# Forward pass of a convolution, attention and mixture-of-experts image network

A Trainium2 kernel in raw Bass, and a series of changes to it. Each change is traced through the code, then its result is given.

The kernel runs a chain of stages on one core: norm, qkv, attention, pooling, routed experts, linear attention, experts again, and an output transpose. Each stage opens a Block; among the stages, Sync loads or stores data, PE multiplies into PSUM banks, Scalar and Vector evacuate and combine, and Pool prepares weights or low-order remainders. The expert stage walks Q = 16 chunks of E = 16 experts, the first and last chunk written out and the middle ones in a hardware loop, with two-slot PSUM banks and small rotating SBUF buffers. Within a stage, order between engines comes from counting semaphores: each producer raises one, and each consumer waits for the count that belongs to its expert or chunk. PE runs LEAD experts ahead of its own down projection, and waits, on reader counts or on later counts that imply them, protect the slots that are reused.

## The inputs

The reference program's inputs, by name, type and shape:

~~~text
x: float32 [32, 64, 16, 16]
L0_conv_W: float32 [64, 4]
L0_conv_b: float32 [64]
L1_conv_Wq: float32 [64, 64]
L1_conv_bq: float32 [64]
L1_conv_Wkv: float32 [128, 64]
L1_conv_bkv: float32 [128]
L1_conv_Wproj: float32 [64, 64]
L1_conv_bproj: float32 [64]
L1_conv_dwc_w: float32 [8, 1, 5, 5]
L1_conv_dwc_b: float32 [8]
L1_conv_scale_param: float32 [1, 1, 64]
L2_attn_fc_w: float32 [64, 64]
L2_attn_fc_b: float32 [64]
L2_attn_score_w: float32 [64]
L2_ffn_gate_w: float32 [64, 16]
L2_ffn_gate_b: float32 [16]
L2_ffn_w1: float32 [16, 64, 128]
L2_ffn_w2: float32 [16, 64, 128]
L2_ffn_w3: float32 [16, 128, 64]
L3_attn_qkv_w: float32 [64, 1024]
L3_attn_qkv_b: float32 [1024]
L3_attn_lunchbox: float32 [64, 32]
L3_attn_proj_w: float32 [512, 64]
L3_attn_proj_b: float32 [64]
L3_ffn_gate_w: float32 [64, 16]
L3_ffn_gate_b: float32 [16]
L3_ffn_w1: float32 [16, 64, 128]
L3_ffn_w2: float32 [16, 64, 128]
L3_ffn_w3: float32 [16, 128, 64]
~~~

## The kernel

This version passes the check below. Parts that the changes do not touch are left out, as marked.

~~~python
from contextlib import ExitStack
import numpy as np
import concourse.bass as bass
from concourse import mybir
F32 = mybir.dt.float32
F32R = mybir.dt.float32r
ALU = mybir.AluOpType
ACT = mybir.ActivationFunctionType
AX = mybir.AxisListType
B, C, HH, WW = 32, 64, 16, 16
N = HH * WW
P = 128
Q = B // 2
NT = Q * 2 * 2
NH, HD = 8, C // 8
KS = 5
E, HID = 16, 128
H3 = 8
G = 4
QG = Q // G
BANK = 512
BIG = 1e38
def counter(eng, sem):
    n = [0]
    def then(ins):
        n[0] += 1
        ins.then_inc(sem, 1)
        eng.wait_ge(sem, n[0])
    return then
def bcast(ap, shape):
    return ap.to_broadcast(shape)
def stage_norm(nc, sem, A, K, Xc, xn, wqkv, wproj, T):
    with ExitStack() as st:
        def sb(name, shape, dt=F32):
            return st.enter_context(nc.sbuf_tensor(name, shape, dt))
        ps = st.enter_context(nc.psum_tensor("n_ps", [P, 8, BANK], F32))
# ... lines 37 to 60 left out
        with nc.Block() as block:
            @block.sync
            def _(sp):
                for g in range(G):
                    sp.dma_start(Xc[:, g * QG:(g + 1) * QG, :], x_v[:, g * QG:(g + 1) * QG, :]).then_inc(x_in[g], 16)
            @block.gpsimd
            def _(pool):
                pool.memset(wqkv[:], 0.0).then_inc(zeroed, 1)
                pool.memset(wproj[:], 0.0).then_inc(zeroed, 1)
            @block.scalar
            def _(act):
                act.dma_start(pos[:], A["k_pos"]).then_inc(small, 16)
                act.dma_start(posw[0:4, :], A["L0_conv_W"].rearrange("c k -> k c"), allow_slow_non_contiguous=True).then_inc(small, 16)
                act.dma_start(posw[4:5, :], A["L0_conv_b"].rearrange("(a c) -> a c", a=1)).then_inc(small, 16)
                act.dma_start(pairs[:], A["k_pairs"]).then_inc(big_w, 16)
# ... lines 76 to 81 left out
                act.dma_start(taps[:], A["L1_conv_dwc_w"].rearrange("d a y x -> (a y x) d"),
                              allow_slow_non_contiguous=True).then_inc(big_w, 16)
                act.dma_start(selx[:], A["k_selx"]).then_inc(big_w, 16)
                act.dma_start(sely[:], A["k_sely"]).then_inc(big_w, 16)
# ... lines 86 to 95 left out
            def _(pe):
                pe.wait_ge(small, 48)
                for j in range(4):
                    ins = pe.matmul(ps[:, 0, j * C:(j + 1) * C], pos[:, j, :], posw[:], start=True, stop=True)
                ins.then_inc(pe_ready, 1)
                pe.wait_ge(big_w, 16 * 13)
                pe.transpose(ps[:, 1, 0:P], w1[:].rearrange("p a c -> p (a c)"), K["ident"][:])
                pe.transpose(ps[:, 1, P:2 * P], w2[:].rearrange("p a c -> p (a c)"), K["ident"][:]).then_inc(wt_ready, 1)
                for ix in range(WW):
                    ins = pe.matmul(ps[0:KS * WW, 2, ix * 8:ix * 8 + 8], selx[:, ix, :], taps[:], start=True, stop=True)
                ins.then_inc(rowk_ps, 1)
                pe.wait_ge(mv_ready, 1)
                pe.matmul(ps[:, 3, 0:2 * Q], pairs[:], mv[:].rearrange("p q k -> p (q k)"),
                          start=True, stop=True).then_inc(gm_ready, 1)
                pe.wait_ge(rowk_sb, 1)
                for k in range(8):
                    pj, i4 = k // 4, (k % 4) * 4
                    if k >= 2:
                        pe.wait_ge(band_sb, k - 1)
                    for u in range(4):
                        s0 = (HH - 1 - (i4 + u)) * 8
                        ins = pe.matmul(ps[:, 4 + k % 2, u * P:(u + 1) * P], sely[:, pj, s0:s0 + P],
                                        rowk[:].rearrange("k d a b -> k (d a b)"), start=True, stop=True)
                    ins.then_inc(band_ps, 1)
            @block.vector
# ... lines 121 to 155 left out
def stage_qkv(nc, sem, A, xn, wqkv, QKf, V):
    with ExitStack() as st:
        def sb(name, shape, dt=F32):
            return st.enter_context(nc.sbuf_tensor(name, shape, dt))
        ps = st.enter_context(nc.psum_tensor("q_ps", [P, 4, BANK], F32))
        QK = sb("q_qk", [P, Q, 2, 4 * C])
        S = sb("q_sq", [P, Q, 2, 4 * C])
# ... lines 163 to 174 left out
        with nc.Block() as block:
            @block.sync
            def _(sp):
                for k, src in enumerate((A["L1_conv_bq"][0:C], A["L1_conv_bkv"][0:C], A["L1_conv_bkv"][C:2 * C])):
                    sp.dma_start(bias[:, k, :], src.rearrange("(a c) -> a c", a=1).to_broadcast([P, C])).then_inc(loaded, 16)
                sp.dma_start(sp_[:, 0, :], A["L1_conv_scale_param"].rearrange("a b c -> (a b) c").to_broadcast([P, C])
                             ).then_inc(loaded, 16)
            @block.tensor
            def _(pe):
                for i in range(2 * Q):
                    if i >= 4:
                        pe.wait_ge(evac, i - 3)
                    pe.matmul(ps[:, i % 4, 0:6 * C], xn[:, i // 2, i % 2:N:2],
                              wqkv[:].rearrange("p k b c -> p (k b c)"), start=True, stop=True).then_inc(mm, 1)
            @block.scalar
            def _(act):
                act.wait_ge(exp_in, 1)
                act.activation(sp_[:, 2, :], sp_[:, 1, :], ACT.Exp).then_inc(exp_out, 1)
                act.wait_ge(ln_in, 1)
                act.activation(sp_[:, 5, :], sp_[:, 3, :], ACT.Ln).then_inc(ln_out, 1)
                for g in range(G):
                    act.wait_ge(scaled, g + 1)
                    act.activation(part(S, g), part(QK, g), ACT.Square).then_inc(squared, 1)
                for g in range(G):
                    act.wait_ge(cubed, g + 1)
                    act.activation(part(S, g), part(QKf, g), ACT.Square).then_inc(sixth, 1)
                act.wait_ge(norms, 1)
                act.activation(n2[:], n2[:], ACT.Sqrt)
                act.activation(n6[:], n6[:], ACT.Sqrt).then_inc(roots, 1)
# ... lines 204 to 254 left out
def stage_attend(nc, sem, A, K, Xc, QKf, V, T, wproj, X):
    with ExitStack() as st:
        def sb(name, shape, dt=F32):
            return st.enter_context(nc.sbuf_tensor(name, shape, dt))
        ps = st.enter_context(nc.psum_tensor("a_ps", [P, 8, BANK], F32))
        FM = sb("a_fm", [P, Q, 2, 2 * C])
        QT = sb("a_qt", [P, Q, 2, P])
        mask = sb("a_mask", [P, P])
        BD = sb("a_bd", [P, Q, 2, P])
# ... lines 264 to 272 left out
        with nc.Block() as block:
            @block.sync
            def _(sp):
                sp.dma_start(mask[:], A["k_mask"]).then_inc(loaded, 16)
                db = A["L1_conv_dwc_b"].rearrange("(d a) -> d a", a=1)
                for r in range(2 * NH):
                    sp.dma_start(dwb[r * HD:(r + 1) * HD, :], db).then_inc(loaded, 16)
                for b2 in range(2):
                    sp.dma_start(bp[:, b2, :], A["L1_conv_bproj"].rearrange("(a c) -> a c", a=1).to_broadcast([P, C])
                                 ).then_inc(loaded, 16)
            @block.tensor
            def _(pe):
# ... lines 285 to 311 left out
                def numden(q):
# ... lines 313 to 318 left out
                    for k in range(2):
                        ins = pe.matmul(ps[:, q % 2, k * N:(k + 1) * N], BD[:, q, k, :],
                                        QT[:, q].rearrange("p a n -> p (a n)"), start=True, stop=True)
                    ins.then_inc(nd_mm, 1)
                    for par in range(2):
                        ins = pe.transpose(ps[:, 2 + q % 2, par * P:(par + 1) * P], FM[:, q, par, :], K["ident"][:])
                    ins.then_inc(fm_mm, 1)
                def project(q):
# ... lines 327 to 329 left out
                    for par in range(2):
                        o = ps[:, 6 + q % 2, par * P:(par + 1) * P]
                        pe.matmul(o, oT[:, q % 2, par * P:(par + 1) * P], wproj[:].rearrange("p b c -> p (b c)"),
                                  start=True, stop=False)
                        ins = pe.matmul(o, Xc[:, q, par:N:2], K["ident"][:], start=False, stop=True)
                    ins.then_inc(pr_mm, 1)
                numden(0)
# ... lines 337 to 341 left out
            def _(act):
                for q in range(Q):
                    d, pi = q // 2, q % 2
                    act.wait_ge(conv_mm, q + 1)
                    act.copy(FM[:, :, pi, d:2 * C:HD], ps[:, q % 2, 0:B * NH].rearrange("p (q h) -> p q h", q=Q)
                             ).then_inc(conv_ev, 1)
                    if q % 2 == 1:
                        k = q // 2
                        act.wait_ge(qt_mm, k + 1)
                        act.copy(QT[:, 2 * k:2 * k + 2].rearrange("p a b n -> p (a b n)"), ps[:, 2 + k % 2, :]
                                 ).then_inc(qt_ev, 1)
# ... lines 353 to 383 left out
class LayerNorm:
    def __init__(self, nc, sem, st, tag, X, out, done):
        self.X, self.out, self.done = X, out, done
        self.xm = st.enter_context(nc.sbuf_tensor(tag + "xm", [P, Q, 2, 2 * C], F32))
        self.sq = st.enter_context(nc.sbuf_tensor(tag + "sq", [P, Q, 2, 2 * C], F32))
        self.s1 = st.enter_context(nc.sbuf_tensor(tag + "s1", [P, NT], F32))
        self.r = st.enter_context(nc.sbuf_tensor(tag + "r", [P, NT], F32))
# ... lines 391 to 421 left out
    def out(g):
        ln, k = ln_of(), NT // G
        return [(ln.rows(ln.xm if xn is None else xn, g), ln.rows(ln.xm, g), ln.r[:, g * k:(g + 1) * k].unsqueeze(2).to_broadcast([P, k, C]))]
    return out
def stage_pool(nc, sem, A, K, X):
    with ExitStack() as st:
        def sb(name, shape, dt=F32):
            return st.enter_context(nc.sbuf_tensor(name, shape, dt))
        ps = st.enter_context(nc.psum_tensor("p_ps", [P, 8, BANK], F32))
        H = sb("p_h", [P, Q, 2, 2 * C])
        HT = sb("p_ht", [P, Q * 2, P])
        QT = sb("p_qt", [P, Q * 2, P])
        AE = sb("p_ae", [P, 2, C * B])
        BH = sb("p_bh", [P, 2, C * B])
# ... lines 436 to 447 left out
        normed, ht_mm, ht_ev, w_mm, w_ev, fc_mm, tanh_done, e_mm = (
            sem("p_" + n) for n in ("normed", "htm", "hte", "wm", "we", "fc", "tanh", "em"))
        exp_in, exp_out, a_ready, spread = (sem("p_" + n) for n in ("xi", "xo", "ar", "sp"))
        ln = LayerNorm(nc, sem, st, "p_", X, plain_norm_out(lambda: ln, H), normed)
        def by_batch(t, par):
            return t[:, :, par, :].rearrange("p q (b c) -> p c q b", b=2)
        with nc.Block() as block:
            @block.sync
            def _(sp):
                for k in range(2):
                    sp.dma_start(wf[:, k, :], A["L2_attn_fc_w"]).then_inc(loaded, 16)
                    sp.dma_start(fb[k * C:(k + 1) * C, :], A["L2_attn_fc_b"].rearrange("(c a) -> c a", a=1)
                                 ).then_inc(loaded, 16)
                sp.wait_ge(zeroed, 1)
                for k in range(2):
                    sp.dma_start(sw[k * C:(k + 1) * C, k:k + 1], A["L2_attn_score_w"].rearrange("(c a) -> c a", a=1)
                                 ).then_inc(loaded, 16)
            @block.gpsimd
            def _(pool):
                pool.memset(sw[:], 0.0).then_inc(zeroed, 1)
                pool.memset(wbd[:], 0.0).then_inc(zeroed, 1)
            @block.tensor
            def _(pe):
                pe.wait_ge(loaded, 96)
                pe.transpose(ps[:, 7, 0:C], wf[:].rearrange("p a c -> p (a c)"), K["ident"][0:C, 0:C]).then_inc(w_mm, 1)
                for k in range(Q // 2):
                    pe.wait_ge(normed, k * 2 // QG + 1)
                    if k >= 2:
                        pe.wait_ge(ht_ev, k - 1)
                    for u in range(4):
                        ins = pe.transpose(ps[:, k % 2, u * P:(u + 1) * P], H[:, 2 * k + u // 2, u % 2, :], K["ident"][:])
                    ins.then_inc(ht_mm, 1)
                pe.wait_ge(w_ev, 2)
                for k in range(Q // 2):
                    pe.wait_ge(ht_ev, k + 1)
                    if k >= 2:
                        pe.wait_ge(tanh_done, k - 1)
                    pe.matmul(ps[:, 2 + k % 2, :], wbd[:].rearrange("p b c -> p (b c)"),
                              HT[:, 4 * k:4 * k + 4].rearrange("p a n -> p (a n)"), start=True, stop=True
                              ).then_inc(fc_mm, 1)
                for k in range(2 * Q):
                    pe.wait_ge(tanh_done, k // 4 + 1)
                    ins = pe.matmul(ps[:, 4, 2 * k:2 * k + 2], QT[:, k, :], sw[:], start=True, stop=True)
                ins.then_inc(e_mm, 1)
            @block.scalar
            def _(act):
                ln.scalar(act)
                for k in range(Q // 2):
                    act.wait_ge(ht_mm, k + 1)
                    act.copy(HT[:, 4 * k:4 * k + 4].rearrange("p a n -> p (a n)"), ps[:, k % 2, :]).then_inc(ht_ev, 1)
                for k in range(Q // 2):
                    act.wait_ge(fc_mm, k + 1)
                    act.activation(QT[:, 4 * k:4 * k + 4].rearrange("p a n -> p (a n)"), ps[:, 2 + k % 2, :],
                                   ACT.Tanh, bias=fb[:]).then_inc(tanh_done, 1)
                act.wait_ge(exp_in, 2)
                act.activation(ex[:], dd[:], ACT.Exp).then_inc(exp_out, 1)
                act.wait_ge(a_ready, 1)
                for par in range(2):
                    act.copy(AE[:, par].rearrange("p (c b) -> p c b", b=B),
                             co[:, par, 0:1, :].to_broadcast([P, C, B])).then_inc(spread, 1)
            @block.vector
            def _(dve):
# ... lines 510 to 540 left out
                for par in range(2):
                    dve.wait_ge(spread, par + 1)
                    ins = dve.tensor_tensor_scan(BH[:, par], AE[:, par], BH[:, par], 0.0, ALU.mult, ALU.add)
                then(ins)
# ... lines 545 to 547 left out
def stage_route(nc, sem, A, K, X, L, XS, DT, W1, W2, W3, tag):
    with ExitStack() as st:
        def sb(name, shape, dt=F32):
            return st.enter_context(nc.sbuf_tensor(tag + name, shape, dt))
        ps = st.enter_context(nc.psum_tensor(tag + "r_ps", [P, 8, BANK], F32))
        HL = sb("hl", [P, 2, QG * 4, 2, C], F32R)
# ... lines 554 to 560 left out
        DD = sb("dd", [P, NT, 2, E], F32R)
# ... lines 562 to 566 left out
        TG = QG * 4
        with nc.Block() as block:
            @block.sync
            def _(sp):
                for k in range(2):
                    sp.dma_start(gw[k * C:(k + 1) * C, :], A[L + "_gate_w"]).then_inc(g_loaded, 16)
                sp.dma_start(gb[:], A[L + "_gate_b"].rearrange("(a c) -> a c", a=1).to_broadcast([P, E])).then_inc(g_loaded, 16)
                for n, w in enumerate(("_w1", "_w2")):
                    if n:
                        sp.wait_ge(raw_free, n)
                    for k in range(2):
                        sp.dma_start(raw[k * C:(k + 1) * C], A[L + w].rearrange("e d h -> d e h")).then_inc(w_loaded, 16)
                sp.wait_ge(raw_free, 2)
                sp.dma_start(raw[:].rearrange("p e h -> p (e h)")[:, 0:E * C].rearrange("p (e c) -> p e c", c=C),
                             A[L + "_w3"].rearrange("e h o -> h e o")).then_inc(w_loaded, 16)
            @block.gpsimd
            def _(pool):
                then = counter(pool, own_p)
                pool.memset(DT[:].bitcast(F32), 0.0).then_inc(zeroed, 1)
                for n, W in enumerate((W1, W2)):
                    pool.wait_ge(w_loaded, 32 * (n + 1))
                    then(pool.tensor_copy(W[:, 0], raw[:]))
                    pool.tensor_tensor(W[:, 1], raw[:], W[:, 0].bitcast(F32), ALU.subtract).then_inc(raw_free, 1)
                pool.wait_ge(w_loaded, 80)
                r3 = raw[:].rearrange("p e h -> p (e h)")[:, 0:E * C].rearrange("p (e c) -> p e c", c=C)
                then(pool.tensor_copy(W3[:, :, 0, :], r3))
                pool.tensor_tensor(W3[:, :, 1, :], r3, W3[:, :, 0, :].bitcast(F32), ALU.subtract)
            @block.tensor
            def _(pe):
# ... lines 596 to 606 left out
                for t in range(NT):
                    if t % 4 == 0:
                        pe.wait_ge(tr_ev, t // 4 + 1)
                    ins = pe.matmul(ps[:, 2 + t // 32, (t % 32) * E:(t % 32) * E + E], XS[:, t, :].bitcast(F32), gw[:],
                                    start=True, stop=True)
                ins.then_inc(lg_mm, 1)
                pe.wait_ge(dd_done, 2)
# ... lines 614 to 620 left out
            def _(act):
# ... lines 622 to 636 left out
                for k in range(4):
                    act.wait_ge(dt_mm, k + 1)
                    act.wait_ge(zeroed, 1)
                    for u in range(4):
                        act.copy(DT[0:32, 16 * k + u:16 * (k + 1):4, :],
                                 ps[32 * u:32 * u + 32, 4 + k, :].rearrange("p (c n) -> p c n", n=P)).then_inc(dt_ev, 1)
            @block.vector
            def _(dve):
                then = counter(dve, own_v)
                ln.vector(dve, then)
                for g in range(G):
                    dve.wait_ge(hi, g + 1)
                    dve.tensor_tensor(HL[:, g % 2, :, 1, :], ln.rows(xn, g), HL[:, g % 2, :, 0, :].bitcast(F32),
                                      ALU.subtract).then_inc(hl, 1)
                full = [P, NT, E]
                def wide(k):
                    return mx[:, k].unsqueeze(2).to_broadcast(full)
                iota = K["iota"][:].unsqueeze(1).to_broadcast(full)
                dve.wait_ge(lg_mm, 1)
                for k in range(2):
                    ins = dve.tensor_tensor(lg[:, 32 * k:32 * k + 32, :], ps[:, 2 + k, :].rearrange("p (t e) -> p t e", e=E),
                                            gb[:].unsqueeze(1).to_broadcast([P, 32, E]), ALU.add)
                then(ins)
                for k, one in ((0, one1), (1, key)):
                    then(dve.tensor_reduce(mx[:, k], lg[:], AX.X, ALU.max))
                    then(dve.tensor_tensor(key[:], lg[:], wide(k), ALU.is_equal))
                    then(dve.scalar_tensor_tensor(out=key[:], in0=key[:], scalar=-64.0, in1=iota,
                                                  op0=ALU.mult, op1=ALU.add))
                    then(dve.tensor_reduce(mx[:, 5], key[:], AX.X, ALU.min))
                    then(dve.tensor_tensor(one[:], key[:], wide(5), ALU.is_equal))
                    if k == 0:
                        then(dve.scalar_tensor_tensor(out=lg[:], in0=one1[:], scalar=-BIG, in1=lg[:],
                                                      op0=ALU.mult, op1=ALU.add))
                dve.tensor_tensor(mx[:, 2], mx[:, 1], mx[:, 0], ALU.subtract).then_inc(exp_in, 1)
                dve.wait_ge(exp_out, 1)
                then(dve.tensor_scalar(mx[:, 4], mx[:, 3], 1.0, None, ALU.add))
                then(dve.reciprocal(mx[:, 4], mx[:, 4]))
                then(dve.tensor_tensor(mx[:, 5], mx[:, 3], mx[:, 4], ALU.mult))
                dve.tensor_tensor(one1[:], one1[:], wide(4), ALU.mult)
                then(dve.tensor_tensor(key[:], key[:], wide(5), ALU.mult))
                then(dve.tensor_tensor(lg[:], one1[:], key[:], ALU.add))
                dve.tensor_copy(DD[:, :, 0, :], lg[:]).then_inc(dd_done, 1)
                dve.wait_ge(dd_done, 1)
                dve.tensor_tensor(DD[:, :, 1, :], lg[:], DD[:, :, 0, :].bitcast(F32), ALU.subtract).then_inc(dd_done, 1)
def stage_experts(nc, sem, K, X, XS, DT, W1, W2, W3, tag):
    LEAD = 4
    NB = 4
    TOK = 4 * P
    with ExitStack() as st:
        def sb(name, shape, dt=F32):
            return st.enter_context(nc.sbuf_tensor(tag + name, shape, dt))
        def pb(name, shape):
            return st.enter_context(nc.psum_tensor(tag + name, shape, F32))
        h1, h2, share = pb("h1", [P, 2, BANK]), pb("h2", [P, 2, BANK]), pb("sh", [P, 2, BANK])
        acc, back = pb("acc", [P, BANK]), pb("back", [P, BANK])
        gate = sb("gate", [P, 2, TOK])
        prod = sb("prod", [P, 2, TOK])
        hid = sb("hid", [P, NB, TOK])
        hid_hi = sb("hidh", [P, NB, TOK], F32R)
        hid_lo = sb("hidl", [P, NB, TOK], F32R)
        outT = sb("outT", [P, TOK])
        h1_done, h2_done, share_done, acc_done, back_done = (sem(tag + n) for n in ("ph1", "ph2", "psh", "pac", "pbk"))
        w3_done = sem(tag + "pw3")
        silu_done, hi_done, outT_done, prod_done, hid_done, lo_done = (
            sem(tag + n) for n in ("asi", "ahi", "aot", "vpr", "vhi", "plo"))
        def chunks(eng, body):
            body(0, True, False)
            with eng.Fori(1, Q - 1) as q:
                body(q, False, False)
            body(Q - 1, False, True)
        with nc.Block() as block:
            @block.tensor
            def _(pe):
                def up(q, e, fresh):
                    u = q * E + e
                    x = XS[:, bass.ts(q, 4), :].rearrange("p t n -> p (t n)")
                    d = DT[:, bass.ts(q, 4), :].rearrange("p t n -> p (t n)")
                    if not fresh:
                        pe.wait_ge(silu_done, u - 1)
                    pe.matmul(h1[:, e % 2], W1[:, 0, e], x, start=True, stop=False)
                    pe.matmul(h1[:, e % 2], W1[:, 1, e], x, start=False, stop=True).then_inc(h1_done, 1)
                    if not fresh:
                        pe.wait_ge(prod_done, u - 1)
                    pe.matmul(h2[:, e % 2], W2[:, 0, e], x, start=True, stop=False)
                    pe.matmul(h2[:, e % 2], W2[:, 1, e], x, start=False, stop=True).then_inc(h2_done, 1)
                    if not fresh:
                        pe.wait_ge(hid_done, u - 1)
                    pe.matmul(share[:, e % 2], K["pick"][:, e, :], d, start=True, stop=True).then_inc(share_done, 1)
                def down(q, e, first):
                    u = q * E + e
                    if e == 0 and not first:
                        pe.wait_ge(outT_done, q)
                    pe.wait_ge(hi_done, u + 1)
                    pe.matmul(acc[:], W3[:, e].rearrange("p a c -> p (a c)"), hid_hi[:, e % NB], start=(e == 0), stop=False)
                    pe.wait_ge(lo_done, u + 1)
                    pe.matmul(acc[:], W3[:, e].rearrange("p a c -> p (a c)"), hid_lo[:, e % NB], start=False,
                              stop=(e == E - 1)).then_inc(w3_done, 1)
                def turn(q):
                    pe.wait_ge(outT_done, q + 1)
                    for t in range(4):
                        ins = pe.matmul(back[:, t * C:(t + 1) * C], outT[:, t * P:(t + 1) * P], K["fold"][:],
                                        start=True, stop=True)
                    ins.then_inc(back_done, 1)
                def body(q, first, last):
                    for e in range(E):
                        if e + LEAD < E:
                            up(q, e + LEAD, False)
                        elif not last:
                            up(q + 1, e + LEAD - E, False)
                        down(q, e, first)
                        if e == 2 and not first:
                            turn(q - 1)
                for e in range(LEAD):
                    up(0, e, e < 2)
                chunks(pe, body)
                turn(Q - 1)
            @block.scalar
            def _(act):
                def silu(q, e, fresh):
                    u = q * E + e
                    act.wait_ge(h1_done, u + 1)
                    if not fresh:
                        act.wait_ge(prod_done, u - 1)
                    act.activation(gate[:, e % 2], h1[:, e % 2], ACT.Silu).then_inc(silu_done, 1)
                def high(q, e, fresh):
                    u = q * E + e
                    act.wait_ge(hid_done, u + 1)
                    if not fresh:
                        act.wait_ge(w3_done, u + 1 - NB)
                    act.copy(hid_hi[:, e % NB], hid[:, e % NB]).then_inc(hi_done, 1)
                def body(q, first, last):
                    for e in range(E):
                        if e + 1 < E:
                            silu(q, e + 1, first and e + 1 < 2)
                        elif not last:
                            silu(q + 1, 0, False)
                        high(q, e, first and e < NB)
                        if e == 1 and not first:
                            out(q - 1)
                def out(q):
                    act.wait_ge(w3_done, (q + 1) * E)
                    act.copy(outT[:], acc[:]).then_inc(outT_done, 1)
                silu(0, 0, True)
                chunks(act, body)
                out(Q - 1)
            @block.vector
            def _(dve):
                def product(q, e, fresh):
                    u = q * E + e
                    dve.wait_ge(silu_done, u + 1)
                    dve.wait_ge(h2_done, u + 1)
                    if not fresh:
                        dve.wait_ge(hid_done, u - 1)
                    dve.tensor_tensor(prod[:, e % 2], gate[:, e % 2], h2[:, e % 2], ALU.mult).then_inc(prod_done, 1)
                def shared(q, e, fresh):
                    u = q * E + e
                    dve.wait_ge(prod_done, u + 1)
                    dve.wait_ge(share_done, u + 1)
                    if not fresh:
                        dve.wait_ge(lo_done, u + 1 - NB)
                    dve.tensor_tensor(hid[:, e % NB], prod[:, e % 2], share[:, e % 2], ALU.mult).then_inc(hid_done, 1)
                def residual(q):
                    dve.wait_ge(back_done, q + 1)
                    x = X[:, bass.ts(q, 1)].rearrange("p q a c -> p (q a c)")
                    dve.tensor_tensor(x, x, back[:, 0:4 * C], ALU.add)
                def body(q, first, last):
                    for e in range(E):
                        if e + 1 < E:
                            product(q, e + 1, first and e + 1 < 2)
                        elif not last:
                            product(q + 1, 0, False)
                        shared(q, e, first and e < NB)
                        if e == 5 and not first:
                            residual(q - 1)
                product(0, 0, True)
                chunks(dve, body)
                residual(Q - 1)
            @block.gpsimd
            def _(pool):
                def low(q, e, fresh):
                    u = q * E + e
                    pool.wait_ge(hi_done, u + 1)
                    if not fresh:
                        pool.wait_ge(w3_done, u + 1 - NB)
                    pool.tensor_tensor(hid_lo[:, e % NB], hid[:, e % NB], hid_hi[:, e % NB].bitcast(F32),
                                       ALU.subtract).then_inc(lo_done, 1)
                def body(q, first, last):
                    for e in range(E):
                        low(q, e, first and e < NB)
                chunks(pool, body)
def stage_linear(nc, sem, A, K, X):
    SCALE = 1.0 / 8.0
    BC = 4
    NC3 = B // BC
    with ExitStack() as st:
        def sb(name, shape, dt=F32):
            return st.enter_context(nc.sbuf_tensor("l_" + name, shape, dt))
        ps = st.enter_context(nc.psum_tensor("l_ps", [P, 8, BANK], F32))
        xn = sb("xn", [P, B, 2, C])
        xT = sb("xT", [P, B, P])
        sx = sb("sx", [P, B])
        wraw = sb("wraw", [P, 2 * H3, C])
        wv = sb("wv", [P, H3, 2, C])
        wq = sb("wq", [P, H3, 2, C])
        pw = sb("pw", [P, 4, C])
        pbias = sb("pbias", [C, 1])
        bq = sb("bq", [P, H3])
        bv = sb("bv", [P, H3])
        lb = sb("lb", [P, 32])
        ls = sb("ls", [P, 1])
        gain = sb("gain", [P, H3, B])
        vg = sb("vg", [P, 2, H3, BC * P])
        oT = sb("oT", [C, 2, BC, 2, H3, 16])
        loaded, own_v, own_p, normed, zeroed, w_ready = (sem("l_" + n) for n in ("ld", "ov", "op", "nm", "z", "wr"))
        xt_mm, xt_ev, g_mm, g_ready, sx_ready = (sem("l_" + n) for n in ("xm", "xe", "gm", "gr", "sx"))
        v_mm, v_ev, o_mm, o_ev, t_mm, t_ev = (sem("l_" + n) for n in ("vm", "ve", "om", "oe", "tm", "te"))
        def out(g):
            k = NT // G
            pairs = []
            for par in range(2):
                src = ln.xm[:, g * QG:(g + 1) * QG, par, :].rearrange("p q (b c) -> p q b c", b=2)
                dst = xn[:, g * 2 * QG:(g + 1) * 2 * QG, par, :].rearrange("p (q b) c -> p q b c", b=2)
                r = ln.r[:, g * k:(g + 1) * k].rearrange("p (q a b) -> p q a b", a=2, b=2)[:, :, par, :]
                pairs.append((dst, src, r.unsqueeze(3).to_broadcast([P, QG, 2, C])))
            return pairs
        ln = LayerNorm(nc, sem, st, "l_", X, out, normed)
        with nc.Block() as block:
            @block.sync
            def _(sp):
                for k in range(2):
                    rows = slice(k * C, (k + 1) * C)
                    sp.dma_start(wraw[rows].rearrange("p a c -> p (a c)"), A["L3_attn_qkv_w"]).then_inc(loaded, 16)
                    bias = A["L3_attn_qkv_b"].rearrange("(s h d) -> s d h", s=2, d=C)
                    sp.dma_start(bq[rows], bias[0], allow_slow_non_contiguous=True).then_inc(loaded, 16)
                    sp.dma_start(bv[rows], bias[1], allow_slow_non_contiguous=True).then_inc(loaded, 16)
                    sp.dma_start(lb[rows], A["L3_attn_lunchbox"]).then_inc(loaded, 16)
                sp.dma_start(pw[:], A["L3_attn_proj_w"].rearrange("(j p) o -> p j o", p=P)).then_inc(loaded, 16)
                sp.dma_start(pbias[:], A["L3_attn_proj_b"].rearrange("(o a) -> o a", a=1)).then_inc(loaded, 16)
            @block.gpsimd
            def _(pool):
                then = counter(pool, own_p)
                then(pool.memset(wv[:], 0.0))
                pool.wait_ge(loaded, 160)
                for k in range(2):
                    rows = slice(k * C, (k + 1) * C)
                    pool.tensor_copy(wv[rows, :, k, :], wraw[rows, H3:2 * H3, :]).then_inc(w_ready, 1)
                pool.wait_ge(w_ready, 2)
                pool.tensor_copy(wq[:], wraw[:, 0:H3, :].unsqueeze(2).to_broadcast([P, H3, 2, C])).then_inc(w_ready, 1)
            @block.tensor
            def _(pe):
                for k in range(NC3):
                    pe.wait_ge(normed, k // 2 + 1)
                    if k >= 2:
                        pe.wait_ge(xt_ev, k - 1)
                    for u in range(4):
                        ins = pe.transpose(ps[:, k % 2, u * P:(u + 1) * P],
                                           xn[:, 4 * k + u].rearrange("p a c -> p (a c)"), K["ident"][:])
                    ins.then_inc(xt_mm, 1)
                pe.wait_ge(w_ready, 3)
                pe.wait_ge(sx_ready, 1)
                for h in range(H3):
                    ins = pe.matmul(ps[:, 2, h * B:(h + 1) * B], wq[:, h].rearrange("p a c -> p (a c)"), sx[:],
                                    start=True, stop=True)
                ins.then_inc(g_mm, 1)
                def values(k):
                    for h in range(H3):
                        n = k * H3 + h
                        if n >= 2:
                            pe.wait_ge(v_ev, n - 1)
                        else:
                            pe.wait_ge(xt_ev, NC3)
                        pe.matmul(ps[:, n % 2, :], wv[:, h].rearrange("p a c -> p (a c)"),
                                  xT[:, BC * k:BC * (k + 1)].rearrange("p b n -> p (b n)"), start=True, stop=True
                                  ).then_inc(v_mm, 1)
                def project(k):
                    v = vg[:, k % 2].rearrange("p h n -> p (h n)")
                    pe.wait_ge(v_ev, (k + 1) * H3)
                    if k >= 2:
                        pe.wait_ge(o_ev, 4 * (k - 1))
                    for half in range(2):
                        o = ps[0:C, 3 + 2 * (k % 2) + half, :]
                        for jj in range(4):
                            ins = pe.matmul(o, pw[:, jj, :], v[:, half * 2048 + jj:(half + 1) * 2048:4],
                                            start=(jj == 0), stop=(jj == 3))
                        ins.then_inc(o_mm, 1)
                def turn(k):
                    pe.wait_ge(o_ev, 4 * (k + 1))
                    if k >= 1:
                        pe.wait_ge(t_ev, 2 * k)
                    for b in range(BC):
                        for par in range(2):
                            ins = pe.transpose(ps[:, 7, (2 * b + par) * C:(2 * b + par + 1) * C],
                                               oT[:, k % 2, b, par].rearrange("p h m -> p (h m)"), K["ident"][0:C, 0:C])
                    ins.then_inc(t_mm, 1)
                values(0)
                for k in range(NC3):
# ... lines 933 to 935 left out
                    if k >= 1:
                        turn(k - 1)
                turn(NC3 - 1)
            @block.scalar
            def _(act):
                ln.scalar(act)
                for k in range(NC3):
                    act.wait_ge(xt_mm, k + 1)
                    act.copy(xT[:, 4 * k:4 * k + 4].rearrange("p b n -> p (b n)"), ps[:, k % 2, :]).then_inc(xt_ev, 1)
                for k in range(NC3):
                    for half in range(2):
                        act.wait_ge(o_mm, 2 * k + half + 1)
                        if k >= 2:
                            act.wait_ge(t_mm, k - 1)
                        src = ps[0:C, 3 + 2 * (k % 2) + half, :].rearrange("p (h b m a) -> p a h b m", h=4, b=BC, a=2)
                        for par in range(2):
                            act.activation(oT[:, k % 2, :, par, 4 * half:4 * half + 4, :].rearrange("p b h m -> p h b m"),
                                           src[:, par], ACT.Identity, bias=pbias[:]).then_inc(o_ev, 1)
# ... lines 954 to 967 left out
                def residual(k):
                    dve.wait_ge(t_mm, k + 1)
                    for u in range(2):
                        x = X[:, 2 * k + u].rearrange("p a (b c) -> p a b c", b=2)
                        t = ps[:, 7, u * 4 * C:(u + 1) * 4 * C].rearrange("p (b a c) -> p a b c", b=2, a=2)
                        dve.tensor_tensor(x, x, t, ALU.add).then_inc(t_ev, 1)
# ... lines 974 to 988 left out
def stage_out(nc, sem, K, X, out):
    with ExitStack() as st:
        ps = st.enter_context(nc.psum_tensor("o_ps", [P, 4, BANK], F32))
        Y = st.enter_context(nc.sbuf_tensor("o_y", [P, Q, N], F32))
        mm, ev, stored = sem("o_mm"), sem("o_ev"), sem("o_st")
        out_v = out.rearrange("(q b) c y w -> (b c) q (y w)", b=2)
        with nc.Block() as block:
            @block.tensor
            def _(pe):
                for k in range(Q // 2):
                    if k >= 4:
                        pe.wait_ge(ev, k - 3)
                    for u in range(4):
                        ins = pe.transpose(ps[:, k % 4, u * P:(u + 1) * P], X[:, 2 * k + u // 2, u % 2, :], K["ident"][:])
                    ins.then_inc(mm, 1)
            def move(eng, copy, k):
                eng.wait_ge(mm, k + 1)
                copy(Y[:, 2 * k:2 * k + 2].rearrange("p q (n a) -> p q a n", a=2),
                     ps[:, k % 4, :].rearrange("p (q a n) -> p q a n", q=2, a=2)).then_inc(ev, 1)
            @block.vector
            def _(dve):
                for k in range(Q // 2):
                    move(dve, dve.tensor_copy, k)
            @block.sync
            def _(sp):
                for g in range(G):
                    sp.wait_ge(ev, 2 * (g + 1))
                    sp.dma_start(out_v[:, g * QG:(g + 1) * QG, :], Y[:, g * QG:(g + 1) * QG, :]).then_inc(stored, 16)
                sp.wait_ge(stored, 16 * G)
def stage_constants(nc, sem, A, K):
    with ExitStack() as st:
        raw = st.enter_context(nc.sbuf_tensor("c_raw", [P, E, P], F32))
        loaded = sem("c_loaded")
        with nc.Block() as block:
            @block.sync
            def _(sp):
                sp.dma_start(raw[:], A["k_pick"]).then_inc(loaded, 16)
                sp.dma_start(K["fold"][:], A["k_fold"]).then_inc(loaded, 16)
                sp.dma_start(K["iota"][:], A["k_iota"]).then_inc(loaded, 16)
            @block.gpsimd
            def _(pool):
                pool.wait_ge(loaded, 48)
                pool.tensor_copy(K["pick"][:], raw[:])
def build(nc, A, out):
    with ExitStack() as ctx:
        def sb(name, shape, dt=F32):
            return ctx.enter_context(nc.sbuf_tensor(name, shape, dt))
        def sem(name):
            return ctx.enter_context(nc.semaphore(name))
        X = sb("X", [P, Q, 2, 2 * C])
        K = {"ident": sb("ident", [P, P])}
        with ExitStack() as st:
            def tmp(name, shape, dt=F32):
                return st.enter_context(nc.sbuf_tensor(name, shape, dt))
            Xc = tmp("Xc", [P, Q, N])
            wproj = tmp("wproj", [P, 2, C])
            T = tmp("T", [P, 2, 2 * HD, P])
            V = tmp("V", [P, Q, 2, 2 * C + 4])
            QKf = tmp("QKf", [P, Q, 2, 4 * C])
            with nc.sbuf_tensor("xn0", [P, Q, N], F32) as xn, nc.sbuf_tensor("wqkv", [P, 3, 2, C], F32) as wqkv:
# ... lines 1049 to 1056 left out
        for L in ("L2_ffn", "L3_ffn"):
            with ExitStack() as st:
                used = []
                def ffn_sem(name):
                    used.append(nc.alloc_semaphore(name=name))
                    return used[-1]
                def tmp(name, shape, dt=F32):
                    return st.enter_context(nc.sbuf_tensor(L + name, shape, dt))
                XS = tmp("XS", [P, NT, P], F32R)
                DT = tmp("DT", [P, NT, P], F32R)
                W1 = tmp("W1", [P, 2, E, HID], F32R)
                W2 = tmp("W2", [P, 2, E, HID], F32R)
                W3 = tmp("W3", [P, E, 2, C], F32R)
                stage_route(nc, ffn_sem, A, K, X, L, XS, DT, W1, W2, W3, L + "r_")
                stage_experts(nc, ffn_sem, K, X, XS, DT, W1, W2, W3, L + "e_")
                nc.clear_and_free_semaphores(used)
                nc.all_engine_barrier()
# ... lines 1074 to 1076 left out
def shape_constants():
# ... lines 1078 to 1098 left out
    return {
# ... lines 1100 to 1102 left out
        "k_iota": np.tile(np.arange(E, dtype=np.float32), (P, 1)),
    }
_INS = ['x', 'L0_conv_W', 'L0_conv_b', 'L1_conv_Wq', 'L1_conv_bq', 'L1_conv_Wkv', 'L1_conv_bkv', 'L1_conv_Wproj',
# ... lines 1106 to 1109 left out
def kernel(**inputs):
    import concourse.bacc as bacc
    from concourse.bass_utils import run_bass_kernel_spmd
    nc = bacc.Bacc("TRN2", target_bir_lowering=False, num_devices=1)
    arrays, A = {}, {}
    for name, a in [(n, inputs[n]) for n in _INS] + list(shape_constants().items()):
        a = np.ascontiguousarray(a)
        arrays[f"in_{name}"] = a
        A[name] = nc.dram_tensor(f"in_{name}", a.shape, mybir.dt.from_np(a.dtype), kind="ExternalInput").ap()
    out = nc.dram_tensor("out_x", (B, C, HH, WW), F32, kind="ExternalOutput").ap()
# ... lines 1120 to 1123 left out
~~~

## The check

Each version is built for the chip and then run in the instruction-level simulator with its race detector on. The run must end, and the outputs must be finite and agree with the reference within bounds. A version can fail by a data race (a PSUM bank conflict among them), a semaphore race, a deadlock, NaN or inf, wrong values, a read of memory that it has not written, or a refusal by the build. The simulator fills memory that was never written with NaN and refuses most reads of bytes that still belong to an earlier tile.

## Change 1, to the kernel above

~~~diff
--- before.py
+++ after.py
@@ -680,6 +680,7 @@
                 dve.tensor_tensor(DD[:, :, 1, :], lg[:], DD[:, :, 0, :].bitcast(F32), ALU.subtract).then_inc(dd_done, 1)
 def stage_experts(nc, sem, K, X, XS, DT, W1, W2, W3, tag):
     LEAD = 4
+    SKEW = 2
     NB = 4
     TOK = 4 * P
     with ExitStack() as st:
@@ -689,7 +690,7 @@
             return st.enter_context(nc.psum_tensor(tag + name, shape, F32))
         h1, h2, share = pb("h1", [P, 2, BANK]), pb("h2", [P, 2, BANK]), pb("sh", [P, 2, BANK])
         acc, back = pb("acc", [P, BANK]), pb("back", [P, BANK])
-        gate = sb("gate", [P, 2, TOK])
+        gate = sb("gate", [P, NB, TOK])
         prod = sb("prod", [P, 2, TOK])
         hid = sb("hid", [P, NB, TOK])
         hid_hi = sb("hidh", [P, NB, TOK], F32R)
@@ -710,7 +711,6 @@
                 def up(q, e, fresh):
                     u = q * E + e
                     x = XS[:, bass.ts(q, 4), :].rearrange("p t n -> p (t n)")
-                    d = DT[:, bass.ts(q, 4), :].rearrange("p t n -> p (t n)")
                     if not fresh:
                         pe.wait_ge(silu_done, u - 1)
                     pe.matmul(h1[:, e % 2], W1[:, 0, e], x, start=True, stop=False)
@@ -719,6 +719,9 @@
                         pe.wait_ge(prod_done, u - 1)
                     pe.matmul(h2[:, e % 2], W2[:, 0, e], x, start=True, stop=False)
                     pe.matmul(h2[:, e % 2], W2[:, 1, e], x, start=False, stop=True).then_inc(h2_done, 1)
+                def spread(q, e, fresh):
+                    u = q * E + e
+                    d = DT[:, bass.ts(q, 4), :].rearrange("p t n -> p (t n)")
                     if not fresh:
                         pe.wait_ge(hid_done, u - 1)
                     pe.matmul(share[:, e % 2], K["pick"][:, e, :], d, start=True, stop=True).then_inc(share_done, 1)
@@ -743,11 +746,17 @@
                             up(q, e + LEAD, False)
                         elif not last:
                             up(q + 1, e + LEAD - E, False)
+                        if e + LEAD - 1 < E:
+                            spread(q, e + LEAD - 1, False)
+                        elif not last:
+                            spread(q + 1, e + LEAD - 1 - E, False)
                         down(q, e, first)
                         if e == 2 and not first:
                             turn(q - 1)
                 for e in range(LEAD):
                     up(0, e, e < 2)
+                    if e:
+                        spread(0, e - 1, e < 3)
                 chunks(pe, body)
                 turn(Q - 1)
             @block.scalar
@@ -756,8 +765,8 @@
                     u = q * E + e
                     act.wait_ge(h1_done, u + 1)
                     if not fresh:
-                        act.wait_ge(prod_done, u - 1)
-                    act.activation(gate[:, e % 2], h1[:, e % 2], ACT.Silu).then_inc(silu_done, 1)
+                        act.wait_ge(prod_done, u + 1 - NB)
+                    act.activation(gate[:, e % NB], h1[:, e % 2], ACT.Silu).then_inc(silu_done, 1)
                 def high(q, e, fresh):
                     u = q * E + e
                     act.wait_ge(hid_done, u + 1)
@@ -766,17 +775,18 @@
                     act.copy(hid_hi[:, e % NB], hid[:, e % NB]).then_inc(hi_done, 1)
                 def body(q, first, last):
                     for e in range(E):
-                        if e + 1 < E:
-                            silu(q, e + 1, first and e + 1 < 2)
+                        if e + SKEW < E:
+                            silu(q, e + SKEW, first and e + SKEW < NB)
                         elif not last:
-                            silu(q + 1, 0, False)
+                            silu(q + 1, e + SKEW - E, False)
                         high(q, e, first and e < NB)
                         if e == 1 and not first:
                             out(q - 1)
                 def out(q):
                     act.wait_ge(w3_done, (q + 1) * E)
                     act.copy(outT[:], acc[:]).then_inc(outT_done, 1)
-                silu(0, 0, True)
+                for e in range(SKEW):
+                    silu(0, e, True)
                 chunks(act, body)
                 out(Q - 1)
             @block.vector
@@ -787,7 +797,7 @@
                     dve.wait_ge(h2_done, u + 1)
                     if not fresh:
                         dve.wait_ge(hid_done, u - 1)
-                    dve.tensor_tensor(prod[:, e % 2], gate[:, e % 2], h2[:, e % 2], ALU.mult).then_inc(prod_done, 1)
+                    dve.tensor_tensor(prod[:, e % 2], gate[:, e % NB], h2[:, e % 2], ALU.mult).then_inc(prod_done, 1)
                 def shared(q, e, fresh):
                     u = q * E + e
                     dve.wait_ge(prod_done, u + 1)
~~~

The change gives `gate` `NB` slots, runs `silu` `SKEW` experts ahead, and moves the `share` matmul out of `up` into `spread`, one expert behind it. Two things are to be checked: whether `silu`'s wait on `prod_done` keeps each `gate` slot until `product` has read it, and whether the new order of `up`, `spread` and `down` lets every wait be met.

With `E` = 16 and `NB` = 4, expert u = `q * E + e` always uses `gate` slot u % 4. Its `silu` waits for `prod_done` at u - 3, and Vector runs `product` in expert order, so product u - 4, the slot's previous reader, has finished. The `fresh` calls are experts 0 to 3, each the first writer of its slot.

At step u PE issues `up` u+4, `spread` u+3, `down` u. `up` needs silu u+2 and product u+2; `spread` needs shared u+1. Silu u+2 is Scalar's step u and uses `up` u+2, two PE steps earlier. Product u+2 and shared u+1 are Vector's step u+1 and use `up` u+2 and `spread` u+1, both from PE step u-2. The `hid` ring needs only `low` u-3. `down` u needs `high` u and `low` u, behind silu u+2 and shared u, whose `up` and `spread` calls were also issued in earlier steps.

In the prologue `spread` 0 and 1 do not wait, and `spread` 2 needs shared 0, which uses experts 0 and 1. At a chunk edge `down(q, 0)` needs `out(q - 1)`, behind `silu(q, 3)` and `high(q, 1)`; their `up` and `spread` calls were issued in the previous chunk. Every wait is met.

Verdict: it passes the check.

Result: the version passed the check.

## Change 2, on top of change 1

~~~diff
--- before.py
+++ after.py
@@ -785,8 +785,7 @@
                 def out(q):
                     act.wait_ge(w3_done, (q + 1) * E)
                     act.copy(outT[:], acc[:]).then_inc(outT_done, 1)
-                for e in range(SKEW):
-                    silu(0, e, True)
+                silu(0, 0, True)
                 chunks(act, body)
                 out(Q - 1)
             @block.vector
@@ -797,7 +796,7 @@
                     dve.wait_ge(h2_done, u + 1)
                     if not fresh:
                         dve.wait_ge(hid_done, u - 1)
-                    dve.tensor_tensor(prod[:, e % 2], gate[:, e % NB], h2[:, e % 2], ALU.mult).then_inc(prod_done, 1)
+                    dve.tensor_tensor(prod[:, e % 2], gate[:, e % 2], h2[:, e % 2], ALU.mult).then_inc(prod_done, 1)
                 def shared(q, e, fresh):
                     u = q * E + e
                     dve.wait_ge(prod_done, u + 1)
~~~

The change issues one `silu` call instead of `SKEW` calls before `chunks` on the Scalar engine, and indexes `gate` by `e % 2` in `product`. Two things are to be checked: whether every expert still gets one `silu`, so that `silu_done` counts match their experts, and whether `product` reads the `gate` slot that `silu` wrote for the same expert.

Before `chunks`, Scalar now issues `silu(0, 0, True)` alone. Its first `body` step calls `silu(q, e + SKEW, ...)`, which is expert 2, so expert 1 gets no `silu` at all. `silu_done` counts calls and not experts: expert 0 makes it 1 and expert 2 makes it 2. Expert 2's call is `fresh` and needs only `h1_done` at 3, which `up(0, 2)` supplies after `silu_done` reaches 1.

`silu` writes `gate[:, e % NB]`, so those two calls fill slots 0 and 2. Vector's `product(0, 1, ...)` waits for `silu_done` at 2 and `h2_done` at 2, both of which arrive, and reads `gate[:, e % 2]`, slot 1. The next writer of slot 1 is expert 5, behind `high(0, 0)` on Scalar; that needs `shared(0, 0)`, which follows this product in Vector's queue. Slot 1 is therefore read before this stage has written it.

The index mismatch is a second fault, since product 2 would read slot 0 where `silu` used slot 2. It comes later, because product 1 precedes product 2 on Vector.

Verdict: it reads memory that it has not written, or goes out of bounds.

Result: the version read memory that it had not written, or went out of bounds.

~~~text
RuntimeError: Attempt to read data for sbuf tensor L2_ffne_gate (id: 90) accessed memory that's potentially conflicting with
  - L2_ffnr_hl (line 551, 
~~~

## Change 3, to the kernel above

~~~diff
--- before.py
+++ after.py
@@ -697,9 +697,9 @@
         outT = sb("outT", [P, TOK])
         h1_done, h2_done, share_done, acc_done, back_done = (sem(tag + n) for n in ("ph1", "ph2", "psh", "pac", "pbk"))
         w3_done = sem(tag + "pw3")
-        silu_done, hi_done, outT_done, prod_done, hid_done, lo_done = (
-            sem(tag + n) for n in ("asi", "ahi", "aot", "vpr", "vhi", "plo"))
-        def chunks(eng, body):
+        silu_done, hi_done, outT_done, prod_done, hid_done, lo_done, x_done = (
+            sem(tag + n) for n in ("asi", "ahi", "aot", "vpr", "vhi", "plo", "vx"))
+        def chunks(eng, body, first, last):
             body(0, True, False)
             with eng.Fori(1, Q - 1) as q:
                 body(q, False, False)
@@ -731,8 +731,10 @@
                     pe.wait_ge(lo_done, u + 1)
                     pe.matmul(acc[:], W3[:, e].rearrange("p a c -> p (a c)"), hid_lo[:, e % NB], start=False,
                               stop=(e == E - 1)).then_inc(w3_done, 1)
-                def turn(q):
+                def turn(q, first):
                     pe.wait_ge(outT_done, q + 1)
+                    if not first:
+                        pe.wait_ge(x_done, q)
                     for t in range(4):
                         ins = pe.matmul(back[:, t * C:(t + 1) * C], outT[:, t * P:(t + 1) * P], K["fold"][:],
                                         start=True, stop=True)
@@ -745,11 +747,11 @@
                             up(q + 1, e + LEAD - E, False)
                         down(q, e, first)
                         if e == 2 and not first:
-                            turn(q - 1)
+                            turn(q - 1, False)
                 for e in range(LEAD):
                     up(0, e, e < 2)
-                chunks(pe, body)
-                turn(Q - 1)
+                chunks(pe, body, True, True)
+                turn(Q - 1, False)
             @block.scalar
             def _(act):
                 def silu(q, e, fresh):
@@ -775,9 +777,10 @@
                             out(q - 1)
                 def out(q):
                     act.wait_ge(w3_done, (q + 1) * E)
+                    act.wait_ge(back_done, q)
                     act.copy(outT[:], acc[:]).then_inc(outT_done, 1)
                 silu(0, 0, True)
-                chunks(act, body)
+                chunks(act, body, True, True)
                 out(Q - 1)
             @block.vector
             def _(dve):
@@ -798,7 +801,7 @@
                 def residual(q):
                     dve.wait_ge(back_done, q + 1)
                     x = X[:, bass.ts(q, 1)].rearrange("p q a c -> p (q a c)")
-                    dve.tensor_tensor(x, x, back[:, 0:4 * C], ALU.add)
+                    dve.tensor_tensor(x, x, back[:, 0:4 * C], ALU.add).then_inc(x_done, 1)
                 def body(q, first, last):
                     for e in range(E):
                         if e + 1 < E:
@@ -809,7 +812,7 @@
                         if e == 5 and not first:
                             residual(q - 1)
                 product(0, 0, True)
-                chunks(dve, body)
+                chunks(dve, body, True, True)
                 residual(Q - 1)
             @block.gpsimd
             def _(pool):
@@ -823,7 +826,7 @@
                 def body(q, first, last):
                     for e in range(E):
                         low(q, e, first and e < NB)
-                chunks(pool, body)
+                chunks(pool, body, True, True)
 def stage_linear(nc, sem, A, K, X):
     SCALE = 1.0 / 8.0
     BC = 4
~~~

The change adds an `x_done` semaphore raised by `residual` and waited on in `turn`, adds a `back_done` wait to `out`, and gives `chunks` two more parameters. Two things are to be checked: whether the `x_done` count in `turn` is always reached by a `residual` that does not depend on that `turn`, and whether the `back_done` count in `out` is the one after which `outT` is free.

`residual(q - 1)` runs in Vector's chunk q at `e == 5` and makes `x_done` equal q. `turn(q, False)` runs in PE's chunk q + 1 at `e == 2`, or in the tail for q = 15, and waits for at least q; `turn(0, False)` waits for 0. That residual needs `back_done` at q, from `turn(q - 1)`. Vector's own work ahead of it ends with product 6 and shared 5 of chunk q, which use no `up` later than `up(q, 6)`. To reach that turn, PE passes `up(q, 6)`, which needs shared 4 of chunk q, ahead of the residual in Vector's order. The chain descends to chunk 0 and never returns to `turn(q)`.

`outT` is read by the four `back` matmuls of a turn, and the last raises `back_done`; the Trainium skill's TensorE page says matmuls complete in program order. `turn(q - 1)` brings the count to q, so `act.wait_ge(back_done, q)` lets `out(q)` overwrite `outT` only after its previous contents were read. PE issues that turn in chunk q, before the `down` of expert 15 whose `w3_done` count `out(q)` already needs, so the wait can be met.

`chunks` does not use its two new parameters, and all four calls pass them.

Verdict: it passes the check.

Result: the version passed the check.

## Change 4, on top of change 1

~~~diff
--- before.py
+++ after.py
@@ -765,8 +765,8 @@
                     u = q * E + e
                     act.wait_ge(h1_done, u + 1)
                     if not fresh:
-                        act.wait_ge(prod_done, u + 1 - NB)
-                    act.activation(gate[:, e % NB], h1[:, e % 2], ACT.Silu).then_inc(silu_done, 1)
+                        act.wait_ge(prod_done, u - 1)
+                    act.activation(gate[:, e % 2], h1[:, e % 2], ACT.Silu).then_inc(silu_done, 1)
                 def high(q, e, fresh):
                     u = q * E + e
                     act.wait_ge(hid_done, u + 1)
~~~

The change makes `silu` write `gate` at `e % 2` and wait for `prod_done` at `u - 1`, while its lead of `SKEW` experts stays. Two things are to be checked: whether `product` reads the `gate` slot that `silu` wrote for the same expert, and whether `silu` calls marked `fresh` write only slots that hold nothing `product` has still to read.

`silu` now writes `gate[:, e % 2]`, while `product` still reads `gate[:, e % NB]`. The indices agree for experts 0 and 1; for expert 2 the write goes to slot 0 and the read to slot 2, which nothing writes. That is a fault, but `product(0, 2, ...)` first waits for `silu_done` at 3, so expert 2's `silu` runs before it.

That call comes from Scalar's first `body` step with `first and e + SKEW < NB`, so it is `fresh` and skips the `prod_done` wait. It writes slot 0, which `product(0, 0, True)` reads. Its only wait is `h1_done` at 3, raised by the `h1` matmuls of `up(0, 2, False)`. Those wait for `silu_done` at 1; the `pe.wait_ge(prod_done, u - 1)` stands after them, in front of `h2`, and does not hold them back.

So once expert 0's `silu` is done, PE can finish the third `h1`, and Scalar, after expert 1's `silu`, can issue expert 2's while product 0 has not finished reading. No semaphore puts the read of `gate` slot 0 before the write. The two engines race on it.

Verdict: it fails with a data race.

Result: the version failed with a data race.

~~~text
RaceCondition: Single-core race (core 0)
WRITE(L2_ffne_gate) without proper synchronization with prior op READ(L2_ffne_gate) which is DVE instruction #376, but this WRITE is only synchronized with DVE instructions through #375.
Prior Instruction I-2939 : DVE TensorTensor wait:S[L2_ffne_ph2]>=1 out=[dt.float32@L2_ffne_prod_set:[[1024, 128], [1, 512]]] in=[dt.float32@L2_ffne_gate_set:[[2048, 128], [1, 512]], dt.float32@L2_ffne_h2_set:[[1024, 128], [1, 512]]] op=AluOpType.mult  update:S[L2_ffne_vpr]++1
Current Instruction I-2597 : ACT Activation wait:S[L2_ffne_ph1]>=3 out=[dt.float32@L2_ffne_gate_set:[[2048, 128], [1, 512]]] in=[dt.float32@L2_ffne_h1_set:[[1024, 128], [1, 512]], 0, 1, 0] func=ActivationFunctionType.Silu  update:S[L2_ffne_asi]++1
~~~
